# A change to a kernel

A Trainium2 kernel in raw Bass. Each change is traced through the code before it is run; then its result is given, and at the end why.

## The inputs

From the reference program:

~~~python
kernel_name = 'mk_cond_resid_d4_seqx_r4_9d0153'
~~~

The reference program's inputs, by name, type and shape:

~~~text
x: float32 [32, 64, 1024]
itok_B_78_3631: int32 [32]
itok_B_0_15: int32 [32]
itok_B_1_14: int32 [32]
itok_B_2_6: int32 [32]
L0_cond_log_dt: float32 [64]
L0_cond_C: float32 [64, 64, 2]
L0_cond_log_A_real: float32 [64, 64]
L0_cond_A_imag: float32 [64, 64]
L0_cond_D: float32 [64]
L1_cond_weight: float32 [16, 1024, 1024]
L2_cond_weight: float32 [16, 1024, 1024]
L3_cond_W_gate: float32 [2752, 1024]
L3_cond_W_up: float32 [2752, 1024]
L3_cond_W_down: float32 [1024, 2752]
L3_cond_A_gate: float32 [1, 16, 16, 1024]
L3_cond_B_gate: float32 [1, 16, 2752, 16]
L3_cond_A_up: float32 [1, 16, 16, 1024]
L3_cond_B_up: float32 [1, 16, 2752, 16]
L3_cond_A_down: float32 [1, 16, 16, 2752]
L3_cond_B_down: float32 [1, 16, 1024, 16]
~~~

## The kernel

This version passes the check below. Parts that the changes do not touch are left out, as marked.

~~~python
import math
from contextlib import ExitStack
import concourse.bass as bass
from concourse import mybir
F32 = mybir.dt.float32
F32R = mybir.dt.float32r
I32 = mybir.dt.int32
ALU = mybir.AluOpType
ACT = mybir.ActivationFunctionType
P = 128
B, H, L = 32, 64, 1024
LT = L // P
ROWS = B * H
NS = 64
KB = 32
KPAD = P + L
CH = 16
NCHUNK = H // CH
TG = 4
UG = 8
WC = 4
WCO = L // WC
FF = 2752
FT = -(-FF // P)
F0 = 12
F1 = FT - F0
TILE = 512
NTILE = ROWS // TILE
TB = TILE // H
R = 16
NPAN = 2 + 2 * F0 + 1 + LT + 2 * F1 + 1 + LT
RAW = 4
PANB = 12
# ... lines 34 to 36 left out
GATE = (0, 2)
DOWN = (4, 5, 7)
BANK_A, BANK_AD = 7, 6
CHUNK_LINKS = 13
assert NPAN % RAW == 0 and F0 % 2 == 0 and F1 % 2 == 0
PI = float.fromhex("0x1.921fb4p+1")
TWO_PI = 2 * math.pi
# ... lines 44 to 48 left out
MAGIC = 1.5 * 2 ** 23
def build(nc, ins, out):
    with ExitStack() as ctx:
        sem = lambda name: ctx.enter_context(nc.semaphore(name))
        def sb(stack, name, shape, dt=F32):
            return stack.enter_context(nc.sbuf_tensor(name, shape, dt))
        kpad = nc.dram_tensor("kpad", [H, KPAD], F32).ap()
        lora_a = nc.dram_tensor("picked_a", [NTILE, 2, P, TB, LT * R], F32).ap()
        lora_ad = nc.dram_tensor("picked_ad", [NTILE, P, TB, FT * R], F32).ap()
        lora_b = nc.dram_tensor("picked_b", [NTILE, 2 * FT, P, P], F32).ap()
        lora_bd = nc.dram_tensor("picked_bd", [NTILE, LT, P, P], F32).ap()
        X = sb(ctx, "X", [P, LT, ROWS])
        ids = sb(ctx, "ids", [1, 3 * B], I32)
        lora_mask = sb(ctx, "lora_mask", [P, TB, H])
        tick = sb(ctx, "tick", [1, 8])
        with ExitStack() as s:
            toep = sb(s, "toep", [P, 2, TG, L])
            u = sb(s, "u", [P, 2, UG, LT, B])
            urev = sb(s, "urev", [P, 2, UG, LT, B])
# ... lines 68 to 87 left out
            ksb = sb(s, "ksb", [KB, CH, KB])
            zrow = sb(s, "zrow", [H, P])
            masked = sb(s, "masked", [P, 2, 2, LT, B])
        with ExitStack() as s:
            W = sb(s, "W", [P, 2 * WC, LT, WCO])
        with ExitStack() as s:
            xh = sb(s, "xh", [P, LT, TILE], F32R)
            xl = sb(s, "xl", [P, LT, TILE], F32R)
            acth = sb(s, "acth", [P, F0, TILE], F32R)
            actl = sb(s, "actl", [P, F0, TILE], F32R)
            raw = sb(s, "raw", [P, RAW, PANB * P])
            ph = sb(s, "ph", [P, 2, PANB * P], F32R)
            pl = sb(s, "pl", [P, 2, PANB * P], F32R)
            tmh = sb(s, "tmh", [P, 2, TILE], F32R)
            tml = sb(s, "tml", [P, 2, TILE], F32R)
            hid = sb(s, "hid", [P, 2, TILE])
        ps = ctx.enter_context(nc.psum_tensor("ps", [P, 8, 512], F32))
        par_in = sem("par_in")
        ids_in = sem("ids_in")
        consts = sem("consts")
        zero_set = sem("zero_set")
        zero_out = sem("zero_out")
        dve_link = sem("dve_link")
# ... lines 111 to 123 left out
        conv_done = sem("conv_done")
        conv_free = sem("conv_free")
        x1_done = sem("x1_done")
        w_in = [sem(f"w_in{i}") for i in range(2 * WC)]
        w_used = sem("w_used")
        x_added = sem("x_added")
        lora_out = sem("lora_out")
        raw_in = [sem(f"raw_in{i}") for i in range(RAW)]
        hi_ready = sem("hi_ready")
        lo_ready = sem("lo_ready")
        panel_done = sem("panel_done")
        xh_ready = sem("xh_ready")
        xl_ready = sem("xl_ready")
        th_ready = sem("th_ready")
        t_ready = sem("t_ready")
# ... lines 139 to 142 left out
        d_added = sem("d_added")
        y_out = sem("y_out")
        block = ctx.enter_context(nc.Block())
        PAIRS = H // 2
        CONVB = 4
        KBANK = 6
        def bank(i):
            return ps[:, i, :]
        @block.sync
        def _(sp):
            sp.dma_start(par[:], ins["params"]).then_inc(par_in, 16)
            sp.dma_start(drow[:], ins["D"]).then_inc(par_in, 16)
            sp.dma_start(leni[:], ins["length"].to_broadcast([P, B])).then_inc(par_in, 16)
            sp.dma_start(ids[:], ins["ids"]).then_inc(ids_in, 16)
            sp.wait_ge(zero_set, 1)
            sp.dma_start(kpad[:, 0:P], zrow[:]).then_inc(zero_out, 16)
            def load_inputs(g, i):
                sp.dma_start(u[:, i], ins["u"][:, bass.ds(g * UG, UG)]).then_inc(u_in[i], 16)
                sp.dma_start(urev[:, i], ins["urev"][:, bass.ds(g * UG, UG)]).then_inc(u_in[i], 16)
            def load_toeplitz(g, i):
                base = kpad[bass.ds(g * TG, TG), 1:1 + L]
                dims = [[1, P], [KPAD, TG], [1, L]]
                src = bass.AP(tensor=base.tensor, offset=base.offset, ap=dims)
                sp.dma_start(toep[:, i], src).then_inc(toep_in[i], 16)
# ... lines 167 to 183 left out
            for i in range(2):
                sp.wait_ge(conv_done, (NCHUNK - 1) * (CH // 2) + (i + 1) * (TG // 2))
                load_toeplitz(4 * NCHUNK - 2 + i, i)
            sp.wait_ge(ids_in, 16)
            for layer, w in enumerate((ins["w1"], ins["w2"])):
                with sp.Fori(0, B // 2) as it:
                    for half in range(2):
                        pick = sp.value_load(ids[0:1, bass.ds(it * 2 + (layer * B + half), 1)],
                                             min_val=0, max_val=15)
                        for c in range(WC):
                            slot = half * WC + c
                            sp.wait_ge(w_used, it * (2 * WC) + (layer * B * WC + slot + 1))
                            src = w[bass.ds(pick, 1), c].rearrange("a p i o -> (a p) i o")
                            sp.dma_start(W[:, slot], src).then_inc(w_in[slot], 16)
            def load(n, count, src, at=0, incs=32):
                width = src.shape[-1]
                sp.dma_start(raw[:, n % RAW, at:at + width], src).then_inc(raw_in[n % RAW], incs)
            def room(count):
                sp.wait_ge(lo_ready, count + 1)
            def load_adapter(n, count, t, k):
                room(count)
                load(n, count, lora_a[bass.ds(t, 1), k].rearrange("t p b w -> (t p) (b w)"))
# ... lines 206 to 210 left out
            def load_gate_up(n, t, j, pan):
                room(t * NPAN + j * 4 + n)
                load(n, 0, ins["wgu"][bass.ds(pan, 1)].rearrange("a p w -> (a p) w"), incs=16)
                load(n, 0, lora_b[bass.ds(t, 1), bass.ds(pan, 1)].rearrange("t a p w -> (t a p) w"),
                     at=LT * P, incs=16)
            sp.wait_ge(lora_out, NTILE * TB * 16 * 5)
            load_adapter(0, 0, 0, 0)
            load_adapter(1, 1, 0, 1)
            with sp.Fori(0, NTILE) as t:
                for k in range(2):
# ... lines 221 to 246 left out
        def _(pool):
# ... lines 248 to 254 left out
            for i, (upper, lower) in enumerate(((0.25, 0.0), (math.pi / 2, 0.0), (2.0, -2.0))):
                pool.wait_ge(consts, 3 + 2 * i)
                pool.memset(quarter[0:NS, i:i + 1], upper).then_inc(consts, 1)
                pool.wait_ge(consts, 4 + 2 * i)
                pool.memset(quarter[NS:P, i:i + 1], lower).then_inc(consts, 1)
            pool.wait_ge(consts, 9)
            pool.memset(lora_mask[:], 0.5).then_inc(consts, 1)
            pool.wait_ge(consts, 10)
            pool.affine_select(out=lora_mask[:], in_=lora_mask[:], compare_op=ALU.is_ge, fill=0.0, base=0,
                               pattern=[[-R, TB], [0, H]], channel_multiplier=1).then_inc(consts, 1)
            pool.wait_ge(consts, 11)
            pool.affine_select(out=lora_mask[:], in_=lora_mask[:], compare_op=ALU.is_ge, fill=0.0, base=R - 1,
                               pattern=[[R, TB], [0, H]], channel_multiplier=-1).then_inc(consts, 1)
            pool.wait_ge(ids_in, 16)
            with pool.Fori(0, NTILE) as t:
                for b in range(TB):
                    pick = pool.value_load(ids[0:1, bass.ds(t * TB + (2 * B + b), 1)], min_val=0, max_val=15)
# ... lines 272 to 277 left out
                    pool.dma_start(lora_b[tile, :, b * R:(b + 1) * R].rearrange("t a r w -> (t a) (r w)"),
                                   ins["lora_b"][one].rearrange("a n r w -> (a n) (r w)")).then_inc(lora_out, 16)
                    pool.dma_start(lora_bd[tile, :, b * R:(b + 1) * R].rearrange("t a r w -> (t a) (r w)"),
                                   ins["lora_bd"][one].rearrange("a n r w -> (a n) (r w)")).then_inc(lora_out, 16)
            with pool.Fori(0, NTILE) as t:
                pool.wait_ge(d_added, t * (2 * LT) + 2 * LT)
                pool.dma_start(out[bass.ds(t, 1)].rearrange("t p l w -> (t p) l w"),
                               X[:, :, bass.ds(t * TILE, TILE)]).then_inc(y_out, 16)
            pool.wait_ge(y_out, 16 * NTILE)
        @block.scalar
        def _(act):
            act.wait_ge(half_arg, 1)
            nc.scalar.activation(ex[:, 8:10], ex[:, 8:10], ACT.Sin).then_inc(half_sin, 1)
            def sines(c):
                act.wait_ge(mag_arg, c + 1)
                nc.scalar.activation(mag[:], mag[:], ACT.Exp).then_inc(exp_done, 1)
                act.wait_ge(sin_arg, c + 1)
                nc.scalar.activation(sin1[:], red[:], ACT.Sin).then_inc(sin_done, 1)
                nc.scalar.activation(sin2[:], red2[:], ACT.Sin).then_inc(sin_done, 1)
            def kernel_out(c):
                act.wait_ge(kmm_done, c + 1)
                if not isinstance(c, int) or c > 0:
                    act.wait_ge(k_out, c * 16)
                nc.scalar.activation(ksb[:], ps[0:KB, KBANK, :].rearrange("a (c b) -> a c b", c=CH),
                                     ACT.Copy).then_inc(k_copied, 1)
                act.wait_ge(k_ready, c + 1)
                dst = kpad[bass.ds(c * CH, CH), P:KPAD].rearrange("c (a b) -> a c b", a=KB)
                act.dma_start(dst, ksb[:]).then_inc(k_out, 16)
            sines(0)
            kernel_out(0)
            with act.Fori(1, NCHUNK) as c:
                sines(c)
                kernel_out(c)
            def come(n, t, j=0):
                act.wait_ge(raw_in[n % RAW], (t * (NPAN // RAW) + j + (n // RAW + 1)) * 32)
                act.wait_ge(panel_done, t * NPAN + j * 4 + (n + 1))
            def cut(n, blocks, t, j=0):
                come(n, t, j)
                nc.scalar.activation(ph[:, n % 2, 0:blocks * P], raw[:, n % RAW, 0:blocks * P],
                                     ACT.Copy).then_inc(hi_ready, 1)
            def cut_adapter(n, blocks, t):
                come(n, t)
                nc.scalar.activation(
                    ph[:, n % 2, 0:blocks * P].rearrange("p (k b r) -> p b k r", b=TB, r=R),
                    raw[:, n % RAW, 0:blocks * P].rearrange("p (b k r) -> p b k r", b=TB, r=R),
                    ACT.Copy).then_inc(hi_ready, 1)
            def cut_rows(t):
                nc.scalar.activation(xh[:], X[:, :, bass.ds(t * TILE, TILE)], ACT.Copy).then_inc(xh_ready, 1)
            def sigmoid(pair, n, t, j=0):
                act.wait_ge(panel_done, t * NPAN + j * 4 + (n + 3))
                nc.scalar.activation(hid[:, pair % 2], bank(GATE[pair % 2]),
                                     ACT.Sigmoid).then_inc(sig_ready, 1)
            cut_adapter(0, LT, 0)
            cut_adapter(1, LT, 0)
            act.wait_ge(x_added, 2 * B + 2)
            cut_rows(0)
            with act.Fori(0, NTILE) as t:
                cut(2, LT + 1, t)
# ... lines 336 to 369 left out
        def _(dve):
            V = nc.vector
            linked = [0]
            def link(ins, before=0):
                linked[0] += 1
                ins.then_inc(dve_link, 1)
                dve.wait_ge(dve_link, before + linked[0])
            def round_turns(t, before=0):
                link(V.tensor_scalar_add(t, t, MAGIC), before)
                link(V.tensor_scalar_add(t, t, -MAGIC), before)
# ... lines 380 to 389 left out
            def tt(out_, a, b, op, before=0):
                link(V.tensor_tensor(out=out_, in0=a, in1=b, op=op), before)
            V.memset(tick[:, 0:1], 0.0).then_inc(conv_free, CONVB)
            link(V.memset(ex[:], 0.0))
            dve.wait_ge(par_in, 48)
            dve.wait_ge(consts, 12)
            two = exi[:, 0:2].bitcast(F32)
            expm1_of(par[:, 0:2], ex[:, 0:2], ex[:, 2:4], ex[:, 4:6], exi[:, 0:2])
            tt(ex[:, 6:8], ex[:, 4:6], two, ALU.mult)
# ... lines 399 to 446 left out
            def over_k(a, c, n):
                return a[:, bass.ds(c * CH, CH)].unsqueeze(2).to_broadcast([P, CH, n])
# ... lines 449 to 459 left out
            def quarter_turns(c, before=0):
                link(V.tensor_scalar(red[:], red[:], quarter[:, 1:2], PI, ALU.add, ALU.min), before)
                link(V.tensor_scalar(red[:], red[:], -PI, None, ALU.max), before)
                r = red[:, :, KB:2 * KB]
                link(V.tensor_scalar(turn[:, :, 0:KB], r, PI / 2, -TWO_PI, ALU.is_gt, ALU.mult), before)
                link(V.scalar_tensor_tensor(out=red2[:], in0=r, scalar=PI / 2, in1=turn[:, :, 0:KB],
                                            op0=ALU.add, op1=ALU.add), before)
                V.tensor_scalar(red2[:], red2[:], PI, -PI, ALU.min, ALU.max).then_inc(sin_arg, 1)
# ... lines 468 to 481 left out
            def add_d(c):
                dve.wait_ge(k_copied, c + 1)
                V.tensor_tensor(out=ksb[0:1, :, 0:1], in0=ksb[0:1, :, 0:1],
                                in1=drow[0:1, bass.ds(c * CH, CH)].unsqueeze(2), op=ALU.add).then_inc(k_ready, 1)
            def add_conv(c, i):
                q = c * (CH // 2) + i
                dve.wait_ge(conv_done, q + 1)
                mi = masked[:, i % 2].rearrange("p e l b -> p e (l b)")
                V.tensor_tensor(out=mi, in0=bank(i % CONVB).rearrange("p (e w) -> p e w", e=2),
                                in1=lmask[:].rearrange("p l b -> p (l b)").unsqueeze(1)
                                .to_broadcast([P, 2, LT * B]), op=ALU.mult).then_inc(conv_free, 1)
                dve.wait_ge(conv_free, q + (CONVB + 1))
                chan = 2 * (i % (UG // 2))
                V.tensor_tensor(out=X[:].rearrange("p l (b h) -> p h l b", h=H)[:, bass.ds(c * CH + 2 * i, 2)],
                                in0=masked[:, i % 2], in1=u[:, i // (UG // 2), chan:chan + 2],
                                op=ALU.add).then_inc(x1_done, 1)
            phases(0)
            quarter_turns(0)
            powers(0)
            add_d(0)
            setup_links = linked[0]
            with dve.Fori(0, NCHUNK - 1) as c:
                linked[0] = setup_links
                before = c * CHUNK_LINKS
# ... lines 506 to 518 left out
            for i in range(CH // 2):
                add_conv(NCHUNK - 1, i)
            dve.wait_ge(x1_done, PAIRS)
            V.memset(tick[:, 1:2], 0.0).then_inc(w_used, 2 * WC)
            V.memset(tick[:, 2:3], 0.0).then_inc(x_added, 2)
            V.memset(tick[:, 3:4], 0.0).then_inc(lo_ready, RAW)
            V.memset(tick[:, 4:5], 0.0).then_inc(panel_done, 2)
            with dve.Fori(0, B) as it:
                for half in range(2):
                    dve.wait_ge(w_used, it * (2 * WC) + (half + 1) * WC + 2 * WC)
                    rows = X[:, :, bass.ds((it * 2 + half) % B * H, H)]
                    V.tensor_tensor(out=rows, in0=bank(half).rearrange("p (l h) -> p l h", h=H), in1=rows,
                                    op=ALU.add).then_inc(x_added, 1)
            def cut(n, blocks, t, j=0):
                dve.wait_ge(hi_ready, t * NPAN + j * 4 + (n + 1))
                V.tensor_tensor(out=pl[:, n % 2, 0:blocks * P], in0=raw[:, n % RAW, 0:blocks * P],
                                in1=ph[:, n % 2, 0:blocks * P].bitcast(F32),
                                op=ALU.subtract).then_inc(lo_ready, 1)
            def cut_adapter(n, blocks, t):
                dve.wait_ge(hi_ready, t * NPAN + (n + 1))
                way = dict(b=TB, r=R)
                V.tensor_tensor(
                    out=pl[:, n % 2, 0:blocks * P].rearrange("p (k b r) -> p b k r", **way),
                    in0=raw[:, n % RAW, 0:blocks * P].rearrange("p (b k r) -> p b k r", **way),
                    in1=ph[:, n % 2, 0:blocks * P].bitcast(F32).rearrange("p (k b r) -> p b k r", **way),
                    op=ALU.subtract).then_inc(lo_ready, 1)
            def cut_rows(t, count):
                dve.wait_ge(xh_ready, count)
                V.tensor_tensor(out=xl[:], in0=X[:, :, bass.ds(t * TILE, TILE)], in1=xh[:].bitcast(F32),
                                op=ALU.subtract).then_inc(xl_ready, 1)
            def adapter(k, count, n, bk, t):
                dve.wait_ge(panel_done, t * NPAN + (n + 3))
                mask, prod, part = lora_mask[:].rearrange("p b h -> p (b h)"), bank(bk), hid[:, count % 2]
                V.tensor_tensor(out=part, in0=prod, in1=mask, op=ALU.mult)
                V.tensor_tensor(out=tmh[:, k], in0=prod, in1=mask, op=ALU.mult).then_inc(th_ready, 1)
                dve.wait_ge(th_ready, t * 3 + (count + 1))
                V.tensor_tensor(out=tml[:, k], in0=part, in1=tmh[:, k].bitcast(F32),
                                op=ALU.subtract).then_inc(t_ready, 1)
            def hidden(pair, at, n, t, j=0):
                count, two_ = t * FT + j * 2 + (pair + 1), pair % 2
                dve.wait_ge(panel_done, t * NPAN + j * 4 + (n + 3))
                dve.wait_ge(sig_ready, count)
                V.tensor_tensor(out=hid[:, two_], in0=hid[:, two_], in1=bank(GATE[two_]),
                                op=ALU.mult).then_inc(silu_ready, 1)
                dve.wait_ge(silu_ready, count)
                one = bass.ds(j * 2 + at, 1) if not isinstance(j, int) else slice(at, at + 1)
                hi, lo = acth[:, one].rearrange("p a w -> p (a w)"), actl[:, one].rearrange("p a w -> p (a w)")
                V.tensor_tensor(out=hi, in0=hid[:, two_], in1=bank(GATE[two_] + 1), op=ALU.mult)
                V.tensor_tensor(out=hid[:, two_], in0=hid[:, two_], in1=bank(GATE[two_] + 1),
                                op=ALU.mult).then_inc(hid_ready, 1)
                dve.wait_ge(hid_ready, count)
                V.tensor_tensor(out=lo, in0=hid[:, two_], in1=hi.bitcast(F32),
                                op=ALU.subtract).then_inc(act_ready, 1)
            def down(o, n, t):
                dve.wait_ge(panel_done, t * NPAN + (n + 3))
                rows = X[:, o, bass.ds(t * TILE, TILE)]
                V.tensor_tensor(out=rows, in0=bank(DOWN[o % 3]), in1=rows, op=ALU.add).then_inc(d_added, 1)
            cut_adapter(0, LT, 0)
            cut_adapter(1, LT, 0)
            cut_rows(0, 1)
# ... lines 579 to 623 left out
        def _(pe):
# ... lines 625 to 633 left out
            def convolve(c, g):
                half = g // 2
                pe.wait_ge(toep_in[g % 2], (c * 2 + (half + 1)) * 16)
                pe.wait_ge(u_in[half], (c + 1) * 32)
                for i in range(2):
                    pair = 2 * g + i
                    pe.wait_ge(conv_free, c * (CH // 2) + (pair + 1))
                    for e in range(2):
                        tile = toep[:, g % 2, 2 * i + e]
                        rows = urev[:, half, (pair % 4) * 2 + e].rearrange("p l b -> p (l b)")
                        for d in range(LT):
                            n = (LT - d) * B
                            last = mm(ps[:, pair % CONVB, (e + 1) * LT * B - n:(e + 1) * LT * B],
                                      lhsT=tile[:, d * P:(d + 1) * P], rhs=rows[:, 0:n],
                                      start=d == 0, stop=d == LT - 1)
                    last.then_inc(conv_done, 1)
# ... lines 650 to 655 left out
                convolve(c, 3)
            for g in range(4):
                convolve(NCHUNK - 1, g)
            with pe.Fori(0, B) as it:
                for half in range(2):
                    pe.wait_ge(x_added, it * 2 + (half + 1))
                    seq = (it * 2 + half) % B * H
                    for c in range(WC):
                        slot = half * WC + c
                        pe.wait_ge(w_in[slot], it * 16 + 16)
                        for o in range(WCO // P):
                            at = (c * (WCO // P) + o) * H
                            for k in range(LT):
                                last = mm(ps[:, half, at:at + H], lhsT=W[:, slot, k, o * P:(o + 1) * P],
                                          rhs=X[:, k, bass.ds(seq, H)], start=k == 0, stop=k == LT - 1)
                        last.then_inc(w_used, 1)
            def panel(n, bk, blocks, hi, lo, t, j=0, start=True, stop=True, extra=None, ready=None):
                pe.wait_ge(lo_ready, t * NPAN + j * 4 + (n + RAW + 1))
                moving = [(hi[:, k], lo[:, k]) for k in range(blocks)] + ([extra[0]] if extra else [])
                for k, (mh, ml) in enumerate(moving):
# ... lines 676 to 709 left out
def kernel(**inputs):
# ... lines 711 to 716 left out
    state = [f["L0_log_A_real"].T, np.broadcast_to(f["L0_log_dt"][None, :], (NS, H)), f["L0_A_imag"].T,
             f["L0_C"][:, :, 0].T, f["L0_C"][:, :, 1].T]
    params = np.stack(state, axis=1)
    picked = lambda w: w.reshape(16, WC, WCO, LT, P).transpose(0, 1, 4, 3, 2)
    pad = FT * P - FF
    tiles = lambda w: np.pad(w, ((0, pad), (0, 0))).reshape(FT, P, LT, P).transpose(0, 3, 2, 1)
    wgu = np.stack([tiles(f["L3_W_gate"]), tiles(f["L3_W_up"])], axis=1).reshape(2 * FT, P, LT * P)
# ... lines 724 to 745 left out
    nc = bacc.Bacc("TRN2", target_bir_lowering=False, num_devices=1)
    ins = {k: nc.dram_tensor("in_" + k, v.shape, mybir.dt.from_np(v.dtype), kind="ExternalInput").ap()
           for k, v in arrays.items()}
    out = nc.dram_tensor("y", [NTILE, P, LT, TILE], F32, kind="ExternalOutput").ap()
    build(nc, ins, out)
    run = run_bass_kernel_spmd(nc, [{"in_" + k: v for k, v in arrays.items()}], core_ids=[0])
    y = run.results[0]["y"]
    return np.ascontiguousarray(y.transpose(0, 3, 2, 1).reshape(B, H, L))
~~~

## The check

Each version is built for the chip and then run in the instruction-level simulator with its race detector on. The run must end, and the outputs must be finite and agree with the reference within bounds. A version can fail by a data race, a semaphore race, a deadlock, NaN or inf, wrong values, a read of memory that it has not written, or a refusal by the build. The simulator fills memory that was never written with NaN and refuses most reads of bytes that still belong to an earlier tile.

## Change 1, to the kernel above

~~~diff
--- before.py
+++ after.py
@@ -19,7 +19,13 @@
 TG = 4
 UG = 8
 WC = 4
-WCO = L // WC
+WK = LT // 2
+WN = L // 2
+NPICK = 16
+STEPS = (B + NPICK) // 2
+SPARE = 3
+ROOM = STEPS + 2
+assert STEPS % 2 == 0 and ROOM <= B
 FF = 2752
 FT = -(-FF // P)
 F0 = 12
@@ -37,6 +43,7 @@
 GATE = (0, 2)
 DOWN = (4, 5, 7)
 BANK_A, BANK_AD = 7, 6
+TURN = 4
 CHUNK_LINKS = 13
 assert NPAN % RAW == 0 and F0 % 2 == 0 and F1 % 2 == 0
 PI = float.fromhex("0x1.921fb4p+1")
@@ -57,10 +64,14 @@
         lora_ad = nc.dram_tensor("picked_ad", [NTILE, P, TB, FT * R], F32).ap()
         lora_b = nc.dram_tensor("picked_b", [NTILE, 2 * FT, P, P], F32).ap()
         lora_bd = nc.dram_tensor("picked_bd", [NTILE, LT, P, P], F32).ap()
-        X = sb(ctx, "X", [P, LT, ROWS])
-        ids = sb(ctx, "ids", [1, 3 * B], I32)
-        lora_mask = sb(ctx, "lora_mask", [P, TB, H])
-        tick = sb(ctx, "tick", [1, 8])
+        X = sb(ctx, "X", [P, B + SPARE, LT, H])
+        hid = [X[:, B + k].rearrange("p l h -> p (l h)") for k in range(2)]
+        lora_mask = X[:, B + 2].rearrange("p l h -> p (l h)").rearrange("p (b h) -> p b h", h=H)
+        early = ExitStack()
+        ids = sb(early, "ids", [1, 3 * B], I32)
+        table = sb(early, "table", [2, 3, ROOM], I32)
+        turns = sb(early, "turns", [2, 1], I32)
+        tick = sb(early, "tick", [1, 8])
         with ExitStack() as s:
             toep = sb(s, "toep", [P, 2, TG, L])
             u = sb(s, "u", [P, 2, UG, LT, B])
@@ -88,8 +99,24 @@
             ksb = sb(s, "ksb", [KB, CH, KB])
             zrow = sb(s, "zrow", [H, P])
             masked = sb(s, "masked", [P, 2, 2, LT, B])
+            picki = sb(s, "picki", [2, B], I32)
+            tri = sb(s, "tri", [2, B, B])
+            seqs = sb(s, "seqs", [2, B])
+            steps = sb(s, "steps", [2, ROOM])
+            spare = sb(s, "spare", [2, 2, ROOM])
+            pk = sb(s, "pk", [2, 6, B])
+            pair = sb(s, "pair", [2, B, B])
+            hit = sb(s, "hit", [2, 2, ROOM, B])
+            found = sb(s, "found", [2, 5, ROOM])
         with ExitStack() as s:
-            W = sb(s, "W", [P, 2 * WC, LT, WCO])
+            W = sb(s, "W", [P, WC, WK, WN])
+            wh = sb(s, "wh", [P, WC, WK, WN], F32R)
+            wl = sb(s, "wl", [P, WC, WK, WN], F32R)
+            rh = sb(s, "rh", [P, 2, LT, 2 * H], F32R)
+            rl = sb(s, "rl", [P, 2, LT, 2 * H], F32R)
+            prod = sb(s, "prod", [2 * H, 2, L])
+            ident = sb(s, "ident", [P, P])
+        early.close()
         with ExitStack() as s:
             xh = sb(s, "xh", [P, LT, TILE], F32R)
             xl = sb(s, "xl", [P, LT, TILE], F32R)
@@ -100,7 +127,6 @@
             pl = sb(s, "pl", [P, 2, PANB * P], F32R)
             tmh = sb(s, "tmh", [P, 2, TILE], F32R)
             tml = sb(s, "tml", [P, 2, TILE], F32R)
-            hid = sb(s, "hid", [P, 2, TILE])
         ps = ctx.enter_context(nc.psum_tensor("ps", [P, 8, 512], F32))
         par_in = sem("par_in")
         ids_in = sem("ids_in")
@@ -124,14 +150,24 @@
         conv_done = sem("conv_done")
         conv_free = sem("conv_free")
         x1_done = sem("x1_done")
-        w_in = [sem(f"w_in{i}") for i in range(2 * WC)]
-        w_used = sem("w_used")
-        x_added = sem("x_added")
+        w_in = [sem(f"w_in{i}") for i in range(WC)]
+        table_ready = sem("table_ready")
+        ident_set = sem("ident_set")
+        mask_set = sem("mask_set")
+        w_hi = sem("w_hi")
+        w_lo = sem("w_lo")
+        chunk_done = sem("chunk_done")
+        rows_hi = sem("rows_hi")
+        rows_cut = sem("rows_cut")
+        prod_copied = sem("prod_copied")
+        turned = sem("turned")
+        step_added = sem("step_added")
         lora_out = sem("lora_out")
         raw_in = [sem(f"raw_in{i}") for i in range(RAW)]
         hi_ready = sem("hi_ready")
         lo_ready = sem("lo_ready")
         panel_done = sem("panel_done")
+        rows_done = sem("rows_done")
         xh_ready = sem("xh_ready")
         xl_ready = sem("xl_ready")
         th_ready = sem("th_ready")
@@ -154,6 +190,8 @@
             sp.dma_start(drow[:], ins["D"]).then_inc(par_in, 16)
             sp.dma_start(leni[:], ins["length"].to_broadcast([P, B])).then_inc(par_in, 16)
             sp.dma_start(ids[:], ins["ids"]).then_inc(ids_in, 16)
+            sp.dma_start(picki[:], ins["ids"][:, 0:2 * B].rearrange("o (l b) -> (o l) b", l=2)
+                         ).then_inc(ids_in, 16)
             sp.wait_ge(zero_set, 1)
             sp.dma_start(kpad[:, 0:P], zrow[:]).then_inc(zero_out, 16)
             def load_inputs(g, i):
@@ -184,17 +222,19 @@
             for i in range(2):
                 sp.wait_ge(conv_done, (NCHUNK - 1) * (CH // 2) + (i + 1) * (TG // 2))
                 load_toeplitz(4 * NCHUNK - 2 + i, i)
-            sp.wait_ge(ids_in, 16)
+            sp.wait_ge(table_ready, 1)
+            before = 0
             for layer, w in enumerate((ins["w1"], ins["w2"])):
-                with sp.Fori(0, B // 2) as it:
+                count = sp.value_load(turns[layer:layer + 1, 0:1], min_val=B // 4, max_val=STEPS // 2)
+                with sp.Fori(0, count) as it:
                     for half in range(2):
-                        pick = sp.value_load(ids[0:1, bass.ds(it * 2 + (layer * B + half), 1)],
-                                             min_val=0, max_val=15)
+                        pick = sp.value_load(table[layer:layer + 1, 0, bass.ds(it * 2 + half, 1)],
+                                             min_val=0, max_val=NPICK - 1)
                         for c in range(WC):
-                            slot = half * WC + c
-                            sp.wait_ge(w_used, it * (2 * WC) + (layer * B * WC + slot + 1))
-                            src = w[bass.ds(pick, 1), c].rearrange("a p i o -> (a p) i o")
-                            sp.dma_start(W[:, slot], src).then_inc(w_in[slot], 16)
+                            sp.wait_ge(w_lo, (it * 2 + (before + half)) * WC + (c + 1))
+                            sp.dma_start(W[:, c], w[bass.ds(pick, 1), c].rearrange("a p i o -> (a p) i o")
+                                         ).then_inc(w_in[c], 16)
+                before = count * 2
             def load(n, count, src, at=0, incs=32):
                 width = src.shape[-1]
                 sp.dma_start(raw[:, n % RAW, at:at + width], src).then_inc(raw_in[n % RAW], incs)
@@ -214,6 +254,7 @@
                 load(n, 0, lora_b[bass.ds(t, 1), bass.ds(pan, 1)].rearrange("t a p w -> (t a p) w"),
                      at=LT * P, incs=16)
             sp.wait_ge(lora_out, NTILE * TB * 16 * 5)
+            sp.wait_ge(rows_done, 1)
             load_adapter(0, 0, 0, 0)
             load_adapter(1, 1, 0, 1)
             with sp.Fori(0, NTILE) as t:
@@ -258,14 +299,20 @@
                 pool.wait_ge(consts, 4 + 2 * i)
                 pool.memset(quarter[NS:P, i:i + 1], lower).then_inc(consts, 1)
             pool.wait_ge(consts, 9)
-            pool.memset(lora_mask[:], 0.5).then_inc(consts, 1)
-            pool.wait_ge(consts, 10)
-            pool.affine_select(out=lora_mask[:], in_=lora_mask[:], compare_op=ALU.is_ge, fill=0.0, base=0,
-                               pattern=[[-R, TB], [0, H]], channel_multiplier=1).then_inc(consts, 1)
-            pool.wait_ge(consts, 11)
-            pool.affine_select(out=lora_mask[:], in_=lora_mask[:], compare_op=ALU.is_ge, fill=0.0, base=R - 1,
-                               pattern=[[R, TB], [0, H]], channel_multiplier=-1).then_inc(consts, 1)
-            pool.wait_ge(ids_in, 16)
+            pool.memset(tri[:], 1.0).then_inc(consts, 1)
+            pool.iota(seqs[:], pattern=[[1, B]], base=0, channel_multiplier=0,
+                      allow_small_or_imprecise_dtypes=True).then_inc(consts, 1)
+            pool.iota(steps[:], pattern=[[1, ROOM]], base=0, channel_multiplier=0,
+                      allow_small_or_imprecise_dtypes=True).then_inc(consts, 1)
+            for k in range(2):
+                pool.iota(spare[:, k].rearrange("l (t u) -> l t u", u=2), pattern=[[0, ROOM // 2], [2 - k, 2]],
+                          base=B, channel_multiplier=0,
+                          allow_small_or_imprecise_dtypes=True).then_inc(consts, 1)
+            pool.memset(X[:, B:B + SPARE], 0.0).then_inc(consts, 1)
+            pool.wait_ge(consts, 15)
+            pool.affine_select(out=tri[:], in_=tri[:], compare_op=ALU.is_ge, fill=0.0, base=-1,
+                               pattern=[[1, B], [-1, B]], channel_multiplier=0).then_inc(consts, 1)
+            pool.wait_ge(ids_in, 32)
             with pool.Fori(0, NTILE) as t:
                 for b in range(TB):
                     pick = pool.value_load(ids[0:1, bass.ds(t * TB + (2 * B + b), 1)], min_val=0, max_val=15)
@@ -279,10 +326,23 @@
                                    ins["lora_b"][one].rearrange("a n r w -> (a n) (r w)")).then_inc(lora_out, 16)
                     pool.dma_start(lora_bd[tile, :, b * R:(b + 1) * R].rearrange("t a r w -> (t a) (r w)"),
                                    ins["lora_bd"][one].rearrange("a n r w -> (a n) (r w)")).then_inc(lora_out, 16)
+            pool.wait_ge(step_added, 2)
+            pool.memset(ident[:], 0.0).then_inc(ident_set, 1)
+            pool.wait_ge(ident_set, 1)
+            pool.affine_select(out=ident[:], in_=ident[:], compare_op=ALU.not_equal, fill=1.0, base=0,
+                               pattern=[[-1, P]], channel_multiplier=1).then_inc(ident_set, 1)
+            pool.wait_ge(rows_done, 1)
+            pool.memset(lora_mask, 0.5).then_inc(mask_set, 1)
+            pool.wait_ge(mask_set, 1)
+            pool.affine_select(out=lora_mask, in_=lora_mask, compare_op=ALU.is_ge, fill=0.0, base=0,
+                               pattern=[[-R, TB], [0, H]], channel_multiplier=1).then_inc(mask_set, 1)
+            pool.wait_ge(mask_set, 2)
+            pool.affine_select(out=lora_mask, in_=lora_mask, compare_op=ALU.is_ge, fill=0.0, base=R - 1,
+                               pattern=[[R, TB], [0, H]], channel_multiplier=-1).then_inc(mask_set, 1)
             with pool.Fori(0, NTILE) as t:
                 pool.wait_ge(d_added, t * (2 * LT) + 2 * LT)
-                pool.dma_start(out[bass.ds(t, 1)].rearrange("t p l w -> (t p) l w"),
-                               X[:, :, bass.ds(t * TILE, TILE)]).then_inc(y_out, 16)
+                pool.dma_start(out[bass.ds(t, 1)].rearrange("t p b l h -> (t p) b l h"),
+                               X[:, bass.ds(t * TB, TB)]).then_inc(y_out, 16)
             pool.wait_ge(y_out, 16 * NTILE)
         @block.scalar
         def _(act):
@@ -308,6 +368,47 @@
             with act.Fori(1, NCHUNK) as c:
                 sines(c)
                 kernel_out(c)
+            def cut_chunk(g, c):
+                act.wait_ge(w_in[c], (g + 1) * 16)
+                act.wait_ge(chunk_done, g * WC + (c + 1))
+                nc.scalar.activation(wh[:, c], W[:, c], ACT.Copy).then_inc(w_hi, 1)
+            def copy_product(g, half, o):
+                act.wait_ge(chunk_done, g * WC + (2 * o + 2 + WC))
+                nc.scalar.activation(prod[:, half, o * WN:(o + 1) * WN], bank(2 * half + o),
+                                     ACT.Copy).then_inc(prod_copied, 1)
+            def step_rows_hi(s, half, added):
+                seqs = [act.value_load(table[layer:layer + 1, 1 + k, bass.ds(s, 1)],
+                                       min_val=0, max_val=B + SPARE - 1) for k in range(2)]
+                act.wait_ge(step_added, added)
+                for k, seq in enumerate(seqs):
+                    nc.scalar.activation(rh[:, half, :, k * H:(k + 1) * H],
+                                         X[:, bass.ds(seq, 1)].rearrange("p a l h -> p (a l) h"),
+                                         ACT.Copy).then_inc(rows_hi, 1)
+            def picked_turn(it, base, first):
+                for half in range(2):
+                    s = it * 2 + half
+                    g = base + s
+                    lag = not (first and half == 0)
+                    cut_chunk(g, 0)
+                    if lag:
+                        copy_product(g - 1, 1 - half, 0)
+                    cut_chunk(g, 1)
+                    cut_chunk(g, 2)
+                    if lag:
+                        copy_product(g - 1, 1 - half, 1)
+                    cut_chunk(g, 3)
+                    step_rows_hi(s + 1, 1 - half, g + 2)
+            act.wait_ge(table_ready, 1)
+            base = 0
+            for layer in range(2):
+                count = act.value_load(turns[layer:layer + 1, 0:1], min_val=B // 4, max_val=STEPS // 2)
+                step_rows_hi(0, 0, base + 2)
+                picked_turn(0, base, True)
+                with act.Fori(1, count) as it:
+                    picked_turn(it, base, False)
+                base = base + count * 2
+                copy_product(base - 1, 1, 0)
+                copy_product(base - 1, 1, 1)
             def come(n, t, j=0):
                 act.wait_ge(raw_in[n % RAW], (t * (NPAN // RAW) + j + (n // RAW + 1)) * 32)
                 act.wait_ge(panel_done, t * NPAN + j * 4 + (n + 1))
@@ -322,14 +423,15 @@
                     raw[:, n % RAW, 0:blocks * P].rearrange("p (b k r) -> p b k r", b=TB, r=R),
                     ACT.Copy).then_inc(hi_ready, 1)
             def cut_rows(t):
-                nc.scalar.activation(xh[:], X[:, :, bass.ds(t * TILE, TILE)], ACT.Copy).then_inc(xh_ready, 1)
+                nc.scalar.activation(xh[:].rearrange("p l (b h) -> p b l h", h=H),
+                                     X[:, bass.ds(t * TB, TB)], ACT.Copy).then_inc(xh_ready, 1)
             def sigmoid(pair, n, t, j=0):
                 act.wait_ge(panel_done, t * NPAN + j * 4 + (n + 3))
-                nc.scalar.activation(hid[:, pair % 2], bank(GATE[pair % 2]),
+                nc.scalar.activation(hid[pair % 2], bank(GATE[pair % 2]),
                                      ACT.Sigmoid).then_inc(sig_ready, 1)
+            act.wait_ge(rows_done, 1)
             cut_adapter(0, LT, 0)
             cut_adapter(1, LT, 0)
-            act.wait_ge(x_added, 2 * B + 2)
             cut_rows(0)
             with act.Fori(0, NTILE) as t:
                 cut(2, LT + 1, t)
@@ -392,7 +494,7 @@
             V.memset(tick[:, 0:1], 0.0).then_inc(conv_free, CONVB)
             link(V.memset(ex[:], 0.0))
             dve.wait_ge(par_in, 48)
-            dve.wait_ge(consts, 12)
+            dve.wait_ge(consts, 9)
             two = exi[:, 0:2].bitcast(F32)
             expm1_of(par[:, 0:2], ex[:, 0:2], ex[:, 2:4], ex[:, 4:6], exi[:, 0:2])
             tt(ex[:, 6:8], ex[:, 4:6], two, ALU.mult)
@@ -492,13 +594,47 @@
                                 .to_broadcast([P, 2, LT * B]), op=ALU.mult).then_inc(conv_free, 1)
                 dve.wait_ge(conv_free, q + (CONVB + 1))
                 chan = 2 * (i % (UG // 2))
-                V.tensor_tensor(out=X[:].rearrange("p l (b h) -> p h l b", h=H)[:, bass.ds(c * CH + 2 * i, 2)],
+                V.tensor_tensor(out=X[:, 0:B].rearrange("p b l h -> p h l b")[:, bass.ds(c * CH + 2 * i, 2)],
                                 in0=masked[:, i % 2], in1=u[:, i // (UG // 2), chan:chan + 2],
                                 op=ALU.add).then_inc(x1_done, 1)
             phases(0)
             quarter_turns(0)
             powers(0)
             add_d(0)
+            dve.wait_ge(ids_in, 32)
+            dve.wait_ge(consts, 16)
+            over_b = lambda a, n: a.unsqueeze(1).to_broadcast([2, n, B])
+            of_b = lambda a: a.unsqueeze(2).to_broadcast([2, B, B])
+            pick, rank, floor, odd, even, step = (pk[:, i] for i in range(6))
+            link(V.tensor_copy(pick, picki[:]))
+            tt(pair[:], of_b(pick), over_b(pick, B), ALU.is_equal)
+            tt(pair[:], pair[:], tri[:], ALU.mult)
+            link(V.reduce_sum(rank, pair[:], axis=mybir.AxisListType.X))
+            link(V.tensor_scalar(floor, rank, 0.5, -0.25, ALU.mult, ALU.add))
+            round_turns(floor)
+            link(V.scalar_tensor_tensor(out=odd, in0=floor, scalar=-2.0, in1=rank, op0=ALU.mult, op1=ALU.add))
+            link(V.tensor_scalar(even, odd, -1.0, 1.0, ALU.mult, ALU.add))
+            tt(pair[:], of_b(pick), over_b(pick, B), ALU.is_gt)
+            tt(pair[:], pair[:], over_b(even, B), ALU.mult)
+            link(V.reduce_sum(step, pair[:], axis=mybir.AxisListType.X))
+            tt(step, step, floor, ALU.add)
+            link(V.reduce_max(found[:, 0, 0:1], step, axis=mybir.AxisListType.X))
+            link(V.tensor_scalar(found[:, 0, 0:1], found[:, 0, 0:1], 0.5, 0.75, ALU.mult, ALU.add))
+            round_turns(found[:, 0, 0:1])
+            link(V.tensor_copy(turns[:], found[:, 0, 0:1]))
+            tt(hit[:, 1], over_b(step, ROOM), steps[:].unsqueeze(2).to_broadcast([2, ROOM, B]), ALU.is_equal)
+            tt(hit[:, 0], hit[:, 1], over_b(even, ROOM), ALU.mult)
+            tt(hit[:, 1], hit[:, 1], over_b(odd, ROOM), ALU.mult)
+            link(V.reduce_sum(found[:, 0:2], hit[:], axis=mybir.AxisListType.X))
+            tt(pair[:, 0:ROOM], hit[:, 0], over_b(pick, ROOM), ALU.mult)
+            link(V.reduce_sum(found[:, 2], pair[:, 0:ROOM], axis=mybir.AxisListType.X))
+            for k in range(2):
+                tt(hit[:, k], hit[:, k], over_b(seqs[:], ROOM), ALU.mult)
+            link(V.reduce_sum(found[:, 3:5], hit[:], axis=mybir.AxisListType.X))
+            link(V.tensor_scalar(found[:, 0:2], found[:, 0:2], -1.0, 1.0, ALU.mult, ALU.add))
+            tt(found[:, 0:2], found[:, 0:2], spare[:], ALU.mult)
+            tt(found[:, 3:5], found[:, 3:5], found[:, 0:2], ALU.add)
+            V.tensor_copy(table[:], found[:, 2:5]).then_inc(table_ready, 1)
             setup_links = linked[0]
             with dve.Fori(0, NCHUNK - 1) as c:
                 linked[0] = setup_links
@@ -519,16 +655,56 @@
             for i in range(CH // 2):
                 add_conv(NCHUNK - 1, i)
             dve.wait_ge(x1_done, PAIRS)
-            V.memset(tick[:, 1:2], 0.0).then_inc(w_used, 2 * WC)
-            V.memset(tick[:, 2:3], 0.0).then_inc(x_added, 2)
-            V.memset(tick[:, 3:4], 0.0).then_inc(lo_ready, RAW)
+            V.memset(tick[:, 1:2], 0.0).then_inc(w_lo, WC)
+            V.memset(tick[:, 2:3], 0.0).then_inc(chunk_done, WC)
+            V.memset(tick[:, 3:4], 0.0).then_inc(step_added, 2)
+            def cut_chunk(g, c):
+                dve.wait_ge(w_hi, g * WC + (c + 1))
+                V.tensor_tensor(out=wl[:, c], in0=W[:, c], in1=wh[:, c].bitcast(F32),
+                                op=ALU.subtract).then_inc(w_lo, 1)
+            def place(s, k):
+                return dve.value_load(table[layer:layer + 1, 1 + k, bass.ds(s, 1)],
+                                      min_val=0, max_val=B + SPARE - 1)
+            def step_rows_lo(s, g, half):
+                for k in range(2):
+                    seq = place(s, k)
+                    dve.wait_ge(rows_hi, (g + layer) * 2 + (k + 1))
+                    mine = slice(k * H, (k + 1) * H)
+                    V.tensor_tensor(out=rl[:, half, :, mine],
+                                    in0=X[:, bass.ds(seq, 1)].rearrange("p a l h -> p (a l) h"),
+                                    in1=rh[:, half, :, mine].bitcast(F32), op=ALU.subtract).then_inc(rows_cut, 1)
+            def add_step(s, g):
+                for k in range(2):
+                    seq = place(s, k)
+                    dve.wait_ge(turned, g + 1)
+                    rows = X[:, bass.ds(seq, 1)].rearrange("p a l h -> p (a l) h")
+                    ins_ = V.tensor_tensor(out=rows, in0=ps[:, TURN:TURN + 2].rearrange(
+                        "p c (l w) -> p (c l) w", w=2 * H)[:, :, k * H:(k + 1) * H], in1=rows, op=ALU.add)
+                ins_.then_inc(step_added, 1)
+            dve.wait_ge(table_ready, 1)
+            base = 0
+            for layer in range(2):
+                count = dve.value_load(turns[layer:layer + 1, 0:1], min_val=B // 4, max_val=STEPS // 2)
+                step_rows_lo(0, base, 0)
+                for half in range(2):
+                    for c in range(WC):
+                        cut_chunk(base + half, c)
+                    if half == 1:
+                        add_step(0, base)
+                    step_rows_lo(half + 1, base + (half + 1), 1 - half)
+                with dve.Fori(1, count) as it:
+                    for half in range(2):
+                        s = it * 2 + half
+                        for c in range(WC):
+                            cut_chunk(base + s, c)
+                        add_step(s - 1, base + s - 1)
+                        step_rows_lo(s + 1, base + s + 1, 1 - half)
+                base = base + count * 2
+                add_step(count * 2 - 1, base - 1)
+            dve.wait_ge(step_added, base + 2)
             V.memset(tick[:, 4:5], 0.0).then_inc(panel_done, 2)
-            with dve.Fori(0, B) as it:
-                for half in range(2):
-                    dve.wait_ge(w_used, it * (2 * WC) + (half + 1) * WC + 2 * WC)
-                    rows = X[:, :, bass.ds((it * 2 + half) % B * H, H)]
-                    V.tensor_tensor(out=rows, in0=bank(half).rearrange("p (l h) -> p l h", h=H), in1=rows,
-                                    op=ALU.add).then_inc(x_added, 1)
+            V.memset(tick[:, 5:6], 0.0).then_inc(lo_ready, RAW)
+            V.memset(tick[:, 6:7], 0.0).then_inc(rows_done, 1)
             def cut(n, blocks, t, j=0):
                 dve.wait_ge(hi_ready, t * NPAN + j * 4 + (n + 1))
                 V.tensor_tensor(out=pl[:, n % 2, 0:blocks * P], in0=raw[:, n % RAW, 0:blocks * P],
@@ -544,11 +720,13 @@
                     op=ALU.subtract).then_inc(lo_ready, 1)
             def cut_rows(t, count):
                 dve.wait_ge(xh_ready, count)
-                V.tensor_tensor(out=xl[:], in0=X[:, :, bass.ds(t * TILE, TILE)], in1=xh[:].bitcast(F32),
+                way = dict(h=H)
+                V.tensor_tensor(out=xl[:].rearrange("p l (b h) -> p b l h", **way), in0=X[:, bass.ds(t * TB, TB)],
+                                in1=xh[:].bitcast(F32).rearrange("p l (b h) -> p b l h", **way),
                                 op=ALU.subtract).then_inc(xl_ready, 1)
             def adapter(k, count, n, bk, t):
                 dve.wait_ge(panel_done, t * NPAN + (n + 3))
-                mask, prod, part = lora_mask[:].rearrange("p b h -> p (b h)"), bank(bk), hid[:, count % 2]
+                mask, prod, part = lora_mask.rearrange("p b h -> p (b h)"), bank(bk), hid[count % 2]
                 V.tensor_tensor(out=part, in0=prod, in1=mask, op=ALU.mult)
                 V.tensor_tensor(out=tmh[:, k], in0=prod, in1=mask, op=ALU.mult).then_inc(th_ready, 1)
                 dve.wait_ge(th_ready, t * 3 + (count + 1))
@@ -558,21 +736,22 @@
                 count, two_ = t * FT + j * 2 + (pair + 1), pair % 2
                 dve.wait_ge(panel_done, t * NPAN + j * 4 + (n + 3))
                 dve.wait_ge(sig_ready, count)
-                V.tensor_tensor(out=hid[:, two_], in0=hid[:, two_], in1=bank(GATE[two_]),
+                V.tensor_tensor(out=hid[two_], in0=hid[two_], in1=bank(GATE[two_]),
                                 op=ALU.mult).then_inc(silu_ready, 1)
                 dve.wait_ge(silu_ready, count)
                 one = bass.ds(j * 2 + at, 1) if not isinstance(j, int) else slice(at, at + 1)
                 hi, lo = acth[:, one].rearrange("p a w -> p (a w)"), actl[:, one].rearrange("p a w -> p (a w)")
-                V.tensor_tensor(out=hi, in0=hid[:, two_], in1=bank(GATE[two_] + 1), op=ALU.mult)
-                V.tensor_tensor(out=hid[:, two_], in0=hid[:, two_], in1=bank(GATE[two_] + 1),
+                V.tensor_tensor(out=hi, in0=hid[two_], in1=bank(GATE[two_] + 1), op=ALU.mult)
+                V.tensor_tensor(out=hid[two_], in0=hid[two_], in1=bank(GATE[two_] + 1),
                                 op=ALU.mult).then_inc(hid_ready, 1)
                 dve.wait_ge(hid_ready, count)
-                V.tensor_tensor(out=lo, in0=hid[:, two_], in1=hi.bitcast(F32),
+                V.tensor_tensor(out=lo, in0=hid[two_], in1=hi.bitcast(F32),
                                 op=ALU.subtract).then_inc(act_ready, 1)
             def down(o, n, t):
                 dve.wait_ge(panel_done, t * NPAN + (n + 3))
-                rows = X[:, o, bass.ds(t * TILE, TILE)]
-                V.tensor_tensor(out=rows, in0=bank(DOWN[o % 3]), in1=rows, op=ALU.add).then_inc(d_added, 1)
+                rows = X[:, bass.ds(t * TB, TB), o]
+                V.tensor_tensor(out=rows, in0=bank(DOWN[o % 3]).rearrange("p (b h) -> p b h", h=H), in1=rows, op=ALU.add).then_inc(d_added, 1)
+            dve.wait_ge(mask_set, 3)
             cut_adapter(0, LT, 0)
             cut_adapter(1, LT, 0)
             cut_rows(0, 1)
@@ -656,19 +835,43 @@
                 convolve(c, 3)
             for g in range(4):
                 convolve(NCHUNK - 1, g)
-            with pe.Fori(0, B) as it:
+            def chunk(g, half, c):
+                pe.wait_ge(w_lo, g * WC + (c + 1 + WC))
+                to = bank(2 * half + c // 2)
+                for k in range(WK):
+                    at = (c % 2) * WK + k
+                    first, end = at == 0, at == LT - 1
+                    mm(to, lhsT=rh[:, half, at], rhs=wh[:, c, k], start=first, stop=False)
+                    mm(to, lhsT=rh[:, half, at], rhs=wl[:, c, k], start=False, stop=False)
+                    last = mm(to, lhsT=rl[:, half, at], rhs=wh[:, c, k], start=False, stop=end)
+                last.then_inc(chunk_done, 1)
+            def turn_product(g, half):
+                pe.wait_ge(prod_copied, g * 2 + 2)
+                pe.wait_ge(step_added, g + 2)
+                for o in range(LT):
+                    last = nc.tensor.transpose(ps[:, TURN + o // 4, (o % 4) * P:(o % 4 + 1) * P],
+                                               prod[:, half, o * P:(o + 1) * P], ident[:])
+                last.then_inc(turned, 1)
+            def picked_turn(it, base, first):
                 for half in range(2):
-                    pe.wait_ge(x_added, it * 2 + (half + 1))
-                    seq = (it * 2 + half) % B * H
-                    for c in range(WC):
-                        slot = half * WC + c
-                        pe.wait_ge(w_in[slot], it * 16 + 16)
-                        for o in range(WCO // P):
-                            at = (c * (WCO // P) + o) * H
-                            for k in range(LT):
-                                last = mm(ps[:, half, at:at + H], lhsT=W[:, slot, k, o * P:(o + 1) * P],
-                                          rhs=X[:, k, bass.ds(seq, H)], start=k == 0, stop=k == LT - 1)
-                        last.then_inc(w_used, 1)
+                    g = base + it * 2 + half
+                    pe.wait_ge(rows_cut, (g + layer) * 2 + 2)
+                    chunk(g, half, 0)
+                    chunk(g, half, 1)
+                    if not (first and half == 0):
+                        turn_product(g - 1, 1 - half)
+                    chunk(g, half, 2)
+                    chunk(g, half, 3)
+            pe.wait_ge(ident_set, 2)
+            pe.wait_ge(table_ready, 1)
+            base = 0
+            for layer in range(2):
+                count = pe.value_load(turns[layer:layer + 1, 0:1], min_val=B // 4, max_val=STEPS // 2)
+                picked_turn(0, base, True)
+                with pe.Fori(1, count) as it:
+                    picked_turn(it, base, False)
+                base = base + count * 2
+                turn_product(base - 1, 1)
             def panel(n, bk, blocks, hi, lo, t, j=0, start=True, stop=True, extra=None, ready=None):
                 pe.wait_ge(lo_ready, t * NPAN + j * 4 + (n + RAW + 1))
                 moving = [(hi[:, k], lo[:, k]) for k in range(blocks)] + ([extra[0]] if extra else [])
@@ -717,7 +920,8 @@
     state = [f["L0_log_A_real"].T, np.broadcast_to(f["L0_log_dt"][None, :], (NS, H)), f["L0_A_imag"].T,
              f["L0_C"][:, :, 0].T, f["L0_C"][:, :, 1].T]
     params = np.stack(state, axis=1)
-    picked = lambda w: w.reshape(16, WC, WCO, LT, P).transpose(0, 1, 4, 3, 2)
+    picked = lambda w: w.reshape(NPICK, 2, WN, 2, WK, P).transpose(0, 1, 3, 5, 4, 2).reshape(
+        NPICK, WC, P, WK, WN)
     pad = FT * P - FF
     tiles = lambda w: np.pad(w, ((0, pad), (0, 0))).reshape(FT, P, LT, P).transpose(0, 3, 2, 1)
     wgu = np.stack([tiles(f["L3_W_gate"]), tiles(f["L3_W_up"])], axis=1).reshape(2 * FT, P, LT * P)
@@ -746,8 +950,8 @@
     nc = bacc.Bacc("TRN2", target_bir_lowering=False, num_devices=1)
     ins = {k: nc.dram_tensor("in_" + k, v.shape, mybir.dt.from_np(v.dtype), kind="ExternalInput").ap()
            for k, v in arrays.items()}
-    out = nc.dram_tensor("y", [NTILE, P, LT, TILE], F32, kind="ExternalOutput").ap()
+    out = nc.dram_tensor("y", [NTILE, P, TB, LT, H], F32, kind="ExternalOutput").ap()
     build(nc, ins, out)
     run = run_bass_kernel_spmd(nc, [{"in_" + k: v for k, v in arrays.items()}], core_ids=[0])
     y = run.results[0]["y"]
-    return np.ascontiguousarray(y.transpose(0, 3, 2, 1).reshape(B, H, L))
+    return np.ascontiguousarray(y.transpose(0, 2, 4, 3, 1).reshape(B, H, L))
~~~

### Trace

1. The diff in order.
- Constants: WCO becomes WK=4, WN=512; NPICK=16, STEPS=24, ROOM=26, SPARE=3, TURN=4.
- X becomes [P,35,8,64]; `hid` and `lora_mask` become its rows 32, 33 and 34. ids, table, turns and tick go to `early`.
- Planner buffers join the convolution stack. W is reshaped; wh, wl, rh, rl, prod and ident are new.
- w_used and x_added go; table_ready, w_hi, w_lo, chunk_done, rows_hi, rows_cut, prod_copied, turned, step_added, rows_done, ident_set and mask_set come.
- SP: picki load, dynamic weight loop. Pool: iotas, spare memset, ident, late mask, new output view.
- ACT, DVE and PE: paired-step pipeline in banks 0-5. Host: new weight and output layouts.

2. Space. X is 35·2048 = 71680 bytes. Phase 2: W, wh, wl 98304, rh and rl 16384, prod 8192, ident 512, total 123392; with X 195072, plus `early` below 1 KiB. Phase 3 without hid: 16384·2 + 24576·2 + 24576 + 12288·2 + 4096·2 = 139264; with X 210944, against about 212,800 usable. The old phase 3 total was 65536+384+2048+32+139264+4096 = 211360, so it shrinks. The convolution stack grows by about 16.7 KB; its other members are left out, so no total can be formed.

3. `early.close()` puts xh over ids, table, turns and tick. Who still reads them? ACT writes xh after `act.wait_ge(rows_done, 1)`. DVE raises that on its last tick memset, after `dve.wait_ge(step_added, base + 2)`. Pool's ids loads precede ident_set, which PE needs before any chunk. SP's table loads precede w_in, which ACT waits on. All reads are ordered first.

4. consts: it stands at 9 after the quarter memsets; tri 10, seqs 11, steps 12, two spares 14, X memset 15, then `pool.wait_ge(consts, 15)` and affine_select 16. DVE waits 9 for the old data and 16 before the planner. ids_in now totals 32, and both remaining waits ask 32.

5. Planner values. tri keeps j<i, so rank counts earlier equal picks. floor maps rank 0, 1, 2 through -0.25, 0.25, 0.75 to 0, 0, 1. step is the even-ranked members of smaller picks plus floor. Turns: maximum step 0, 1, 2 gives 0.75, 1.25, 1.75, rounded to 1, 1, 2, the ceiling of (m+1)/2. At most 24 steps give 12 turns, at least 16 give 8, matching the bounds. Each dependent op goes through `link` or `tt`; table_ready follows the last. `setup_links` is taken afterwards, so the chunk loop's offsets stay right.

6. Spares: column k=0 holds 32, 34, 32, ...; k=1 holds 32, 33, .... Could both adds of one step hit X[32] without a wait between them? A real step always has its even member. A padding step exists only when the number of steps is odd, hence has an odd index and uses 34 and 33. The even index count*2 is only prefetched, never added. Its table index is at most 24 < 26. Spares were zeroed by Pool, so padding products are zero and finite.

7. Weight slots. w_lo starts at 4: SP's g=0 waits 1..4 pass; g=1, c=0 waits 5, after the subtraction of (0,0), which itself waited w_hi. ACT waits w_in[c] ≥ 16(g+1) and chunk_done ≥ 4g+c+1, so at g=1 wh[c] is overwritten only after chunk (0,c). PE waits w_lo ≥ 4g+c+5. Only one DMA per w_in is in flight.

8. Row counts over layers. ACT and DVE each make 1+2·count row calls per layer, two increments each. Call g of layer 1 has index g+1, matching `(g + layer) * 2`. Is rh[1-half] free when step g+1 is written? `cut_chunk(g, 3)` before it waits 4g+4, meaning chunk (g-1,3) finished. DVE's rl write follows w_hi of the same chunk. At the layer seam ACT waits step_added base+2, raised after the DVE extra prefetch has read rh[0].

9. X data. `step_rows_hi(s + 1, 1 - half, g + 2)` permits add g to be pending; within a layer steps g and g+1 name different sequences, and by parity different spares. Layer 1's first two steps both need all earlier adds. In `add_step` only the second op increments; VectorE's queue is strict FIFO by the Trainium skill's PSUM page, and the semaphore hangs on the producing engine instruction. No reader relies on the first op alone.

10. PSUM. chunk writes bank 2·half+c//2: start at c even, k=0, stop at c odd, k=3, so one group per bank. ACT copies bank 2·half+o after 4g+2o+6. PE reuses that bank at g+2; turn_product(g) has waited prod_copied 2g+2. Transposes fill banks 4 and 5 only after step_added ≥ g+2, hence after the previous DVE read. Several transposes starting in one bank clear bits, not data (PSUM page), and nothing accumulates there.

11. Cycle check at turn g, middle: ACT cuts 0, copies product 0, cuts 1 and 2, copies product 1, cuts 3; of PE it needs only chunks of g-1. PE does chunks 0 and 1, then transposes g-1 with both copies available. DVE cuts four, waits turned ≥ g, adds g-1; ACT's g+2 is then met. At the first turn the lag work is skipped on all three. At the end ACT copies base-1, PE transposes it, DVE adds it. No circular wait.

12. Layout. Host order gives c = output half·2 + input half, as chunk's c//2 and (c%2)·WK+k expect. The transposed product is [feature, k·64+h] per feature block; `add_step` slices k·H into [P,8,64], with one PSUM input. Output permutation (0,2,4,3,1) yields batch, h, l, p. `down` and both cut_rows views match.

13. Mask and hid: Pool writes X[34] after rows_done; DVE waits mask_set 3 before adapters. sigmoid and adapter writes to X[32], X[33] come after rows_done. ident is written after step_added 2, thus after x1_done and all convolution use; raw loads also wait rows_done.

14. Weighing: no fault follows from the printed lines. The riskiest access is the prefetch of step g+1 rows beside the pending add of step g; unique sequences and the parity of `spare` close it, along with `act.wait_ge(step_added, added)`. Residual risk is the convolution-phase space and builder handling of register trip counts. The forecast is a pass.

Verdict before the run: it passes the check (chance of passing: 82 in 100).

### Result

The version passed the check.

## Why change 1 passed

A near version failed with a data race:

~~~text
RaceCondition: Single-core race (core 0)
READ(tri) without proper synchronization with prior op WRITE(tri) which is Pool instruction #22, but this READ is only synchronized with Pool instructions through #18.
Prior Instruction I-814 :  PL TensorScalarAffineSelect wait:S[consts]>=15 out=[dt.float32@tri_set:[[1024, 2], [1, 1024]]] in=[R[Pool_zero], dt.float32@tri_set:[[1024, 2], [1, 1024]]] base=-1 pattern=[[1, 32], [-1, 32]] channel_multiplier=0 compare_op=AluOpType.is_ge fill_value=nan  update:S[consts]++1
[cut]
~~~

From that version to this one (the hunks that bear on the fault; 13 others are left out):

~~~diff
--- before.py
+++ after.py
@@ -313,11 +313,4 @@
             pool.affine_select(out=tri[:], in_=tri[:], compare_op=ALU.is_ge, fill=0.0, base=-1,
                                pattern=[[1, B], [-1, B]], channel_multiplier=0).then_inc(consts, 1)
-            pool.memset(lora_mask[:], 0.5).then_inc(consts, 1)
-            pool.wait_ge(consts, 17)
-            pool.affine_select(out=lora_mask[:], in_=lora_mask[:], compare_op=ALU.is_ge, fill=0.0, base=0,
-                               pattern=[[-R, TB], [0, H]], channel_multiplier=1).then_inc(consts, 1)
-            pool.wait_ge(consts, 18)
-            pool.affine_select(out=lora_mask[:], in_=lora_mask[:], compare_op=ALU.is_ge, fill=0.0, base=R - 1,
-                               pattern=[[R, TB], [0, H]], channel_multiplier=-1).then_inc(consts, 1)
             pool.wait_ge(ids_in, 32)
             with pool.Fori(0, NTILE) as t:
@@ -496,5 +495,5 @@
             link(V.memset(ex[:], 0.0))
             dve.wait_ge(par_in, 48)
-            dve.wait_ge(consts, 12)
+            dve.wait_ge(consts, 9)
             two = exi[:, 0:2].bitcast(F32)
             expm1_of(par[:, 0:2], ex[:, 0:2], ex[:, 2:4], ex[:, 4:6], exi[:, 0:2])
@@ -604,4 +603,5 @@
             add_d(0)
             dve.wait_ge(ids_in, 32)
+            dve.wait_ge(consts, 16)
             over_b = lambda a, n: a.unsqueeze(1).to_broadcast([2, n, B])
             of_b = lambda a: a.unsqueeze(2).to_broadcast([2, B, B])
~~~

The easiest break was the planner's first use of Pool-built constants. Pool raises `consts` from 9: tri memset 10, seqs 11, steps 12, two spare iotas 14, the X memset 15. After `pool.wait_ge(consts, 15)` the `affine_select` on `tri` makes it 16. DVE reads `tri` in `tt(pair[:], pair[:], tri[:], ALU.mult)`, and `dve.wait_ge(consts, 16)` stands before it. Because the select itself waits for all 15, a value of 16 also covers `spare`, `seqs`, `steps` and the zeroed spare rows.

The near version had only `dve.wait_ge(consts, 12)` before the planner. Its message names the write as Pool instruction #22 and says the read is synchronized only through #18: the four increments 13 to 16 lie between. DVE could multiply by a `tri` whose select had not run, or was still writing.

The rule, from the message and the code: a reader on another engine must be ordered after the last write; here, by waiting for the count that the last writer raises. The skill's overview agrees that engines meet only through semaphores. The early wait could fall to 9 because `quarter`, which `quarter_turns` reads, is complete there; whether the left-out lines need more from Pool is not printed, but the pass shows no race.

On a chip. No chip run of this version is shown, and a pass in the simulator leaves that open.

The trace in hindsight. Step 4 decided it: it counted `consts` to 16 and placed the DVE wait before the planner, the very line that the near version lacks. Recounted: X 71680 bytes, phase 2 with X 195072, phase 3 with X 210944, planner buffers 16704, turns between 8 and 12, and 16 − 12 = 4 increments matching #22 − #18. Step 2 left the convolution-phase total open because its other buffers are not printed; the pass settles that it fits, and that the builder takes the register trip counts doubted in step 14. Step 14 named the row prefetch as riskiest; its closing argument holds, though the near run broke at step 4's place. The trace named no second fault.

To carry over. When a planner on one engine starts reading constants built on another, count the shared semaphore up to the last in-place rewrite of each constant and compare that with the reader's wait; an earlier wait that served the old constants may stop short.
